# A change to a kernel

A Trainium2 kernel in Tile. Each change is traced through the code before it is run; then its result is given, and at the end why.

## The inputs

The reference program's inputs, by name, type and shape:

~~~text
x: float32 [8, 8, 256, 256]
L0_conv_fc0_w: float32 [4, 10, 4]
L0_conv_fc0_b: float32 [40]
L0_conv_w_w: float32 [4, 4, 10, 10]
L0_conv_w_b: float32 [4, 40]
L0_conv_sp_w1: float32 [4, 4, 10, 10, 12, 12, 2]
L0_conv_sp_w2: float32 [4, 4, 10, 10, 12, 12, 2]
L0_conv_betas: float32 [4, 4]
L0_conv_fc1_w: float32 [4, 128, 10]
L0_conv_fc1_b: float32 [512]
L0_conv_fc2_w: float32 [4, 2, 128]
L0_conv_fc2_b: float32 [8]
~~~

## The kernel

This version passes the check below. Lines that stand in the diff are not repeated here, as marked.

~~~python
from contextlib import ExitStack
import numpy as np
import concourse.bass as bass
import concourse.tile as tile
from concourse import mybir
from concourse.masks import make_identity
from concourse._compat import with_exitstack
F32 = mybir.dt.float32
AF = mybir.ActivationFunctionType
ALU = mybir.AluOpType
AX = mybir.AxisListType
PSUM = bass.MemoryType.PSUM
NB = 8
C = 8
HW = 256
NPIX = HW * HW
G = 4
WID = 10
NM = 12
HID = 128
EPS = 1e-5
# ... lines 22 to 79 stand in the diff
    def softplus(t, n, name):
        e = const.tile([128, n], F32, tag=f"{name}_e", name=f"{name}_e")
        nc.vector.tensor_scalar(e, t, -1.0, None, ALU.mult)
        nc.vector.tensor_tensor(e, e, t, ALU.max)
        nc.scalar.activation(e, e, AF.Exp, scale=-1.0)
        nc.vector.tensor_scalar(e, e, 1.0, None, ALU.add)
        nc.scalar.activation(e, e, AF.Ln)
        sp = const.tile([128, n], F32, tag=f"{name}_sp", name=f"{name}_sp")
        nc.vector.tensor_scalar(sp, t, 0.0, None, ALU.max)
        nc.vector.tensor_tensor(sp, sp, e, ALU.add)
        nc.vector.tensor_scalar(sp, sp, 1e-20, None, ALU.max)
        rs = const.tile([128, n], F32, tag=f"{name}_rs", name=f"{name}_rs")
        nc.vector.tensor_scalar(rs, sp, 1.1, None, ALU.mult)
# ... lines 93 to 111 stand in the diff
            nc.vector.bn_stats(st[:, i, :], c)
        mv = sb.tile([128, 2], F32, tag="mv", name=f"mv_{name}")
        nc.vector.bn_aggr(mv, st.rearrange("p n s -> p (n s)"))
        p = ps_a(f"p_st_{name}")
        mm(p[:, 0:1], grp, mv[:, 0:1], start=True, stop=True)
        mr = sb.tile([128, 2], F32, tag="mr", name=f"mr_{name}")
        nc.vector.tensor_copy(mr[:, 0:1], p[:, 0:1])
# ... lines 119 to 151 stand in the diff
                        xn[:, r + i // 2, 128 * (i % 2) : 128 * (i % 2 + 1)], ident,
                    )
                nc.vector.tensor_copy(
                    xt[:, :, r : r + 2, :], t.rearrange("p (r f c) -> p f r c", r=2, f=2)
                )
            for i in range(2):
                p = ps_a(f"p_a0_{b}_{half}_{i}")
                for f in range(2):
                    mm(p[:32, :], fw[:, f, :], xt[:, f, 4 * i : 4 * i + 4, :],
                       start=f == 0, stop=f == 1)
                r0 = 8 * half + 4 * i
                nc.vector.tensor_copy(
# ... lines 164 to 170 stand in the diff
                a0[:32, 8 * i : 8 * (i + 1), :].rearrange("p c r -> p (c r)"), ident[:32, :32],
# ... lines 172 to 195 stand in the diff
            )
        nc.vector.tensor_reduce(
# ... lines 198 to 237 stand in the diff
        return bt
# ... lines 239 to 260 stand in the diff
        nc.vector.tensor_tensor(f[:, 0], s[0][:, :, :, 0, :], s[1][:, :, :, 1, :], ALU.subtract)
        nc.vector.tensor_tensor(f[:, 1], s[0][:, :, :, 1, :], s[1][:, :, :, 0, :], ALU.add)
        for q in range(4):
            pq = slice(32 * q, 32 * q + 32)
            for z, slot, part, sign in ((0, 0, 0, 1.0), (0, 1, 1, 1.0), (1, 0, 1, -1.0), (1, 1, 0, 1.0)):
                k0 = 12 * slot + 3 * q
                dst = fz[z][pq, :, :, k0 : k0 + 3].rearrange("p o g k -> p k g o")
                if z == 0:
                    nc.vector.tensor_copy(dst, f[pq, part])
# ... lines 270 to 379 stand in the diff
            return act
        def second(rb, act, acc):
            for g in range(G):
# ... lines 383 to 398 stand in the diff
                        second(*late)
                        if late[0] == 15:
                            residual(t - 1, late[2])
                    late = (rb, act, acc)
            if t == 4:
                between()
        second(*late)
        residual(7, late[2])
        return x1
    def dilate(b, x1):
        mr = group_stats([x1[:, 1 + r, 1 : HW + 1] for r in range(16)], f"y{b}")
        for lo, hi in ((1, 113), (113, 128)):
            nc.sync.dma_start(x1[lo:hi, 0, 1 : HW + 1], x1[lo - 1 : hi - 1, 16, 1 : HW + 1])
            nc.sync.dma_start(x1[lo - 1 : hi - 1, 17, 1 : HW + 1], x1[lo:hi, 1, 1 : HW + 1])
        nc.vector.tensor_scalar(x1[:, 0, :], x1[:, 0, :], edge[:, 0:1], None, ALU.min)
# ... lines 414 to 420 stand in the diff
            nc.vector.tensor_tensor(o, m[:, 0:4], m[:, 1:5], ALU.max)
            nc.vector.tensor_tensor(o, o, m[:, 2:6], ALU.max)
            nc.vector.tensor_scalar(o, o, mr[:, 0:1], mr[:, 1:2], ALU.subtract, ALU.mult)
            nc.vector.tensor_scalar(o[:, :, 0:1], o[:, :, 0:1], PAD, None, ALU.max)
            nc.vector.tensor_scalar(o[:, :, HW - 1 : HW], o[:, :, HW - 1 : HW], PAD, None, ALU.max)
            if r == 0:
                nc.vector.tensor_scalar(o[:, 0, :], o[:, 0, :], edge[:, 2:3], None, ALU.max)
            if r == 12:
                nc.vector.tensor_scalar(o[:, 3, :], o[:, 3, :], edge[:, 3:4], None, ALU.max)
# ... lines 430 to 482 stand in the diff
        f = np.fft.fft2(v.astype(np.float64))[kx][:, :NM].reshape(2 * NM, 4, 3).transpose(1, 0, 2)
        xe[:, : 2 * NM, 0, :, :, 2 + j] = f.real[..., None]
# ... lines 485 to 527 stand in the diff
    }
def kernel(**inputs):
    import concourse.bacc as bacc
    from concourse.bass_utils import run_bass_kernel_spmd as run
    given = {k.replace("L0_conv_", ""): np.asarray(v) for k, v in inputs.items()}
    arrays = {f"in_{k}": np.ascontiguousarray(v) for k, v in {**_tables(), **_layout(**given)}.items()}
    n_img = given["x"].shape[0]
    nc = bacc.Bacc("TRN2", target_bir_lowering=False, num_devices=1)
    aps = {
        k[3:]: nc.dram_tensor(k, v.shape, mybir.dt.from_np(v.dtype), kind="ExternalInput").ap()
        for k, v in arrays.items()
    }
    out = nc.dram_tensor("out", (n_img, C, NPIX), F32, kind="ExternalOutput").ap()
    with tile.TileContext(nc) as tc:
        fno_dilate_kernel(tc, aps, out)
    r = run(nc, [arrays], core_ids=[0])
    return r.results[0]["out"].reshape(n_img, C, HW, HW)
~~~

## The check

Each version is built for the chip and then run in the instruction-level simulator with its race detector on. The run must end, and the outputs must be finite and agree with the reference within bounds. A version can fail by a data race, a semaphore race, a deadlock, NaN or inf, wrong values, a read of memory that it has not written, or a refusal by the build. The simulator fills memory that was never written with NaN and refuses most reads of bytes that still belong to an earlier tile. Tile gives a tile its slot at its first write; tiles of one tag take their slots in the order in which the code first writes them, while other ready work may be reordered; a deadlock over slots is found when the kernel is built.

## Change 1, to the kernel above

~~~diff
--- before.py
+++ after.py
@@ -22,58 +22,63 @@
 PAD = -2.0
 BIG = 3.0e38
 NBLK = 3
-BR = 86
-START = (0, 85, 170)
-CH = 4
-DR = 8
+NCH = 11
+NQ = 4
+CS = 2 * NCH
+PIX = 2 * HW
 @with_exitstack
 def fno_dilate_kernel(ctx: ExitStack, tc: tile.TileContext, a: dict, out: bass.AP):
     nc = tc.nc
     mm = nc.tensor.matmul
+    PE = mybir.EngineType.PE
     const = ctx.enter_context(tc.tile_pool(name="const", bufs=1))
     sb = ctx.enter_context(tc.tile_pool(name="sb", bufs=2))
-    ps = ctx.enter_context(tc.tile_pool(name="ps", bufs=2, space=PSUM))
+    ps = ctx.enter_context(tc.tile_pool(name="ps", bufs=4, space=PSUM))
     def ps_z(name):
-        return ps.tile([128, 2, 512], F32, tag="z", bufs=3, name=name)
+        return ps.tile([128, 2, 512], F32, tag="z", name=name)
     def ps_a(name):
-        return ps.tile([128, 512], F32, tag="a", bufs=2, name=name)
-    ps_t = ps_a
+        return ps_z(name)[:, 0, :]
+    def part(i):
+        return slice(32 * i, 32 * i + 32)
     def load(name, shape):
         t = const.tile(list(shape), F32, tag=f"c_{name}", name=f"c_{name}")
         nc.sync.dma_start(t, a[name])
         return t
     def load_x(b):
-        t = sb.tile([128, 4096], F32, tag="x", name=f"x_{b}")
+        t = sb.tile([128, 4096], F32, tag="x", bufs=1, name=f"x_{b}")
         nc.sync.dma_start(t, a["x"][b].rearrange("c (p f) -> (c p) f", p=16))
         return t
     x_tiles = {0: load_x(0)}
     ident = const.tile([128, 128], F32, tag="ident", name="ident")
     make_identity(nc, ident)
     grp = load("grp", (128, 128))
-    grpx = load("grpx", (128, 24))
     fw = load("fw", (128, 2, 32))
+    fw8 = load("fw8", (128, 8, 32))
     eh0 = load("eh0", (128, 3, 2, 32))
     xe = load("xe", (128, 6, G, 5))
     wext = const.tile([128, G, WID, 5], F32, tag="c_wext", name="c_wext")
     nc.sync.dma_start(wext.rearrange("p g o j -> p (g o j)"), a["wext"].partition_broadcast(128))
-    cosg = load("cosg", (128, NBLK * BR))
-    sing = load("sing", (128, NBLK * BR))
-    binv = load("binv", (128, HW))
-    eh = load("eh", (BR, 3, NBLK, 32))
+    cosg = load("cosg", (128, NBLK * NQ * CS))
+    sing = load("sing", (128, NBLK * NQ * CS))
+    binv = load("binv", (128, 4, HW))
+    eh_f = load("eh_f", (NQ * CS, 3, NBLK, 32))
+    eh_q = load("eh_q", (128, 3, NBLK, 32))
     beta_p = load("beta_p", (128, 4))
     beta_a = const.tile([128, 4 * G], F32, tag="c_beta_a", name="c_beta_a")
     nc.sync.dma_start(beta_a, a["beta"].partition_broadcast(128))
-    bias = load("bias", (128, 4))
-    fc0 = load("fc0", (128, 29))
-    wt = load("wt", (128, 4, 128))
+    bias3 = load("bias3", (128, 1))
+    fc0x = load("fc0x", (128, 6))
+    fc0c = load("fc0c", (128, 3))
+    wbd = load("wbd", (128, WID, G))
+    wbias = load("wbias", (1, 4, WID, G))
+    wt = load("wt", (128, 4, G, 32))
     w1 = load("w1", (128, NBLK, HID))
     w2 = load("w2", (128, G, 47))
     b2 = load("b2", (128, 1))
     edge = load("edge", (128, 4))
-    h = const.tile([128, BR * HW], F32, tag="h", name="h")
-    gz = [const.tile([128, CH, 128], F32, tag=f"gz{i}", name=f"gz{i}") for i in range(2)]
-    for t in gz:
-        nc.gpsimd.memset(t, 0.0)
+    h = const.tile([128, NCH, NQ, PIX], F32, tag="h", name="h")
+    for c in range(NCH):
+        nc.gpsimd.memset(h[:, c], 0.0)
     fz = [const.tile([128, WID, G, 32], F32, tag=f"fz{i}", name=f"fz{i}") for i in range(2)]
     for t in fz:
         nc.gpsimd.memset(t, 0.0)
@@ -93,19 +98,44 @@
         nc.vector.reciprocal(rs, rs)
         return sp, rs
     sp_p, rs_p = softplus(beta_p, 4, "bp")
-    _, rs_a = softplus(beta_a, 4 * G, "ba")
-    spb = const.tile([128, 4], F32, tag="spb", name="spb")
-    nc.vector.tensor_tensor(spb, sp_p, bias, ALU.mult)
-    for l in range(1, 4):
-        nc.vector.tensor_scalar(wt[:, l, :], wt[:, l, :], rs_p[:, l - 1 : l], None, ALU.mult)
+    sp_a, rs_a = softplus(beta_a, 4 * G, "ba")
+    io = const.tile([128, 4 * G], F32, tag="io", name="io")
+    nc.vector.tensor_copy(io[:, 0:4], sp_a[:, 0:4])
+    nc.vector.tensor_tensor(io[:, 4:12], sp_a[:, 4:12], rs_a[:, 0:8], ALU.mult)
+    nc.vector.tensor_copy(io[:, 12:16], rs_a[:, 8:12])
     nc.vector.tensor_scalar(w1, w1, sp_p[:, 3:4], None, ALU.mult)
     for g in range(G):
         nc.vector.tensor_scalar(w2[:, g, :], w2[:, g, :], rs_a[:, 12 + g : 13 + g], None, ALU.mult)
-    wc = const.tile([32, 128], F32, tag="wc", name="wc")
-    p = ps_a("p_wc")
-    mm(p[:29, :128], fc0, wt[:, 0, :], start=True, stop=True)
-    nc.vector.tensor_copy(wc[:29, :], p[:29, :128])
-    def group_stats(chunks, name, want_x=False):
+    wc = const.tile([128, 32], F32, tag="wc", name="wc")
+    p = ps_z("p_wc")
+    for g in range(G):
+        mm(p[32 * g : 32 * g + 6, 0, :32], fc0x[part(g), :], wt[part(g), 0, g, :], start=True, stop=True)
+    mm(p[:3, 1, : WID * G], fc0c, wbd.rearrange("p o g -> p (o g)"), start=True, stop=True)
+    nc.gpsimd.memset(wc, 0.0)
+    for g in range(G):
+        gs = slice(32 * g, 32 * g + 6)
+        nc.vector.tensor_scalar(wc[gs, :], p[gs, 0, :32], sp_p[gs, 0:1], None, ALU.mult)
+    cv = const.tile([3, WID, G], F32, tag="cv", name="cv")
+    nc.vector.tensor_tensor(
+        cv, p[:3, 1, : WID * G].rearrange("p (o g) -> p o g", o=WID),
+        sp_a[:3, 0:4].unsqueeze(1).to_broadcast([3, WID, G]), ALU.mult,
+    )
+    for l in range(3):
+        nc.vector.tensor_tensor(
+            fz[0][0:1, :, :, 24 + l], wbias[:, l],
+            sp_a[0:1, 4 * l : 4 * l + 4].unsqueeze(1).to_broadcast([1, WID, G]), ALU.mult,
+        )
+    nc.vector.tensor_tensor(fz[0][0:1, :, :, 24], fz[0][0:1, :, :, 24], cv[0:1], ALU.add)
+    nc.sync.dma_start(fz[0][24:25, :, :, 24], cv[1:2])
+    nc.sync.dma_start(fz[0][0:1, :, :, 28], cv[2:3])
+    nc.vector.tensor_tensor(
+        wt, wt, io.rearrange("p (l g) -> p l g", l=4).unsqueeze(3).to_broadcast([128, 4, G, 32]), ALU.mult,
+    )
+    nc.vector.tensor_tensor(
+        wext.rearrange("p g o j -> p g (o j)"), wext.rearrange("p g o j -> p g (o j)"),
+        io[:, 0:4].unsqueeze(2).to_broadcast([128, G, 5 * WID]), ALU.mult,
+    )
+    def group_stats(chunks, name):
         n = len(chunks)
         st = sb.tile([128, n, 6], F32, tag="bn", name=f"bn_{name}")
         for i, c in enumerate(chunks):
@@ -119,33 +149,25 @@
         d = sb.tile([128, 1], F32, tag="d", name=f"d_{name}")
         nc.vector.tensor_tensor(d, mv[:, 0:1], mr[:, 0:1], ALU.subtract)
         nc.vector.scalar_tensor_tensor(mv[:, 1:2], d, d, mv[:, 1:2], ALU.mult, ALU.add)
-        def finish(dst, lhs, m):
-            q = ps_a(f"p_sv_{name}_{m}")
-            mm(q[:m, 0:1], lhs, mv[:, 0:1], start=True, stop=True)
-            mm(q[:m, 1:2], lhs, mv[:, 1:2], start=True, stop=True)
-            nc.vector.tensor_copy(dst[:m, 0:1], q[:m, 0:1])
-            nc.vector.tensor_scalar(dst[:m, 1:2], q[:m, 1:2], EPS, None, ALU.add)
-            nc.scalar.activation(dst[:m, 1:2], dst[:m, 1:2], AF.Sqrt)
-            nc.vector.reciprocal(dst[:m, 1:2], dst[:m, 1:2])
-        finish(mr, grp, 128)
-        if not want_x:
-            return mr
-        mx = sb.tile([32, 2], F32, tag="mx", name=f"mx_{name}")
-        finish(mx, grpx, 24)
-        return mr, mx
+        q = ps_a(f"p_sv_{name}")
+        mm(q[:, 0:1], grp, mv[:, 1:2], start=True, stop=True)
+        nc.vector.tensor_scalar(mr[:, 1:2], q[:, 0:1], EPS, None, ALU.add)
+        nc.scalar.activation(mr[:, 1:2], mr[:, 1:2], AF.Sqrt)
+        nc.vector.reciprocal(mr[:, 1:2], mr[:, 1:2])
+        return mr
     def spectrum_x(b):
         x = x_tiles[b]
-        mr, mx = group_stats([x[:, 512 * i : 512 * (i + 1)] for i in range(8)], f"x{b}", True)
+        mr = group_stats([x[:, 512 * i : 512 * (i + 1)] for i in range(8)], f"x{b}")
         a0 = sb.tile([128, 128, 16], F32, tag="A", bufs=1, name=f"a0_{b}")
         for half in range(2):
-            xn = sb.tile([128, 8, HW], F32, tag="w", name=f"xn_{b}_{half}")
+            xn = sb.tile([128, 8, HW], F32, tag="ht", name=f"xn_{b}_{half}")
             nc.vector.tensor_scalar(
                 xn.rearrange("p r w -> p (r w)"), x[:, 2048 * half : 2048 * (half + 1)],
                 mr[:, 0:1], mr[:, 1:2], ALU.subtract, ALU.mult,
             )
-            xt = sb.tile([128, 2, 8, 128], F32, tag="w", name=f"xt_{b}_{half}")
+            xt = sb.tile([128, 2, 8, 128], F32, tag="ht", name=f"xt_{b}_{half}")
             for r in range(0, 8, 2):
-                t = ps_t(f"p_xt_{b}_{half}_{r}")
+                t = ps_a(f"p_xt_{b}_{half}_{r}")
                 for i in range(4):
                     nc.tensor.transpose(
                         t[:, 128 * i : 128 * (i + 1)],
@@ -164,7 +186,7 @@
                     a0[:32, :, r0 : r0 + 4], p[:32, :].rearrange("p (r c) -> p c r", r=4)
                 )
         x2 = sb.tile([128, C, 2, 32], F32, tag="xs", name=f"x2_{b}")
-        t = ps_t(f"p_x2_{b}")
+        t = ps_a(f"p_x2_{b}")
         for i in range(16):
             nc.tensor.transpose(
                 t[:, 32 * i : 32 * (i + 1)],
@@ -172,24 +194,21 @@
             )
         nc.vector.tensor_copy(x2.rearrange("p c f k -> p (c f k)"), t)
         p = ps_a(f"p_xs_{b}")
-        for q in range(4):
-            for part in range(2):
-                n = 0
-                for term in range(2):
-                    for f in range(2):
-                        mm(p[32 * q : 32 * q + 32, 24 * part : 24 * part + 24],
-                           eh0[:, spectrum_table(part, term), f, :],
-                           x2[:, :, f, 12 * term + 3 * q : 12 * term + 3 * q + 3],
-                           start=n == 0, stop=n == 3)
-                        n += 1
+        for k in range(2):
+            for n in range(4):
+                term, f = n // 2, n % 2
+                for q in range(4):
+                    mm(p[part(q), 24 * k : 24 * k + 24], eh0[:, spectrum_table(k, term), f, :],
+                       x2[:, :, f, 12 * term + 3 * q : 12 * term + 3 * q + 3],
+                       start=n == 0, stop=n == 3)
         xe4 = xe.rearrange("p (s k) g j -> p s g j k", s=2)
-        for part in range(2):
+        for k in range(2):
             nc.vector.tensor_copy(
-                xe4[:, part, :, 0:2, :],
-                p[:, 24 * part : 24 * part + 24].rearrange("p (g j k) -> p g j k", g=G, j=2),
+                xe4[:, k, :, 0:2, :],
+                p[:, 24 * k : 24 * k + 24].rearrange("p (g j k) -> p g j k", g=G, j=2),
             )
         bt = sb.tile([128, 2, 3, G, WID], F32, tag="B", bufs=1, name=f"B_{b}_0")
-        prod = sb.tile([128, 6, G, WID, 5], F32, tag="w", name=f"prod_{b}")
+        prod = sb.tile([128, 6, G, WID, 5], F32, tag="ht", name=f"prod_{b}")
         for i in range(6):
             nc.vector.tensor_tensor(
                 prod[:, i], wext, xe[:, i].unsqueeze(2).to_broadcast([128, G, WID, 5]), ALU.mult
@@ -198,40 +217,50 @@
             bt.rearrange("p s k g o -> p (s k g o)"),
             prod.rearrange("p i g o j -> p (i g o) j"), AX.X, ALU.add,
         )
-        return bt, mx
-    def spectrum_table(part, term):
-        return 0 if part == term else (1 if part == 0 else 2)
-    def spectrum_h(b, l, at_w):
-        rows = sb.tile([128, NBLK * WID, G, 32], F32, tag="big", bufs=1, name=f"AT_{b}_{l}")
-        for j0 in range(0, NBLK * WID, 4):
-            n = min(4, NBLK * WID - j0)
-            t = ps_t(f"p_at_{b}_{l}_{j0}")
-            for i in range(n):
-                nc.tensor.transpose(t[:BR, 128 * i : 128 * (i + 1)], at_w[:, :, j0 + i], ident)
-            dst = rows[:BR, j0 : j0 + n].rearrange("p j g k -> p (j g k)")
-            if (j0 // 4) % 2 == 0:
-                nc.vector.tensor_copy(dst, t[:BR, : 128 * n])
-            else:
-                nc.scalar.copy(dst, t[:BR, : 128 * n])
+        return bt, mr
+    def spectrum_table(k, term):
+        return 0 if k == term else (1 if k == 0 else 2)
+    def spectrum_h(b, l, at):
+        rows = sb.tile([128, NBLK * WID * 128], F32, tag="big", bufs=1, name=f"AT_{b}_{l}")
+        if l % 2 == 1:
+            view = rows.rearrange("p (i g k) -> p i g k", g=G, k=32)
+            for j0 in range(0, NBLK * WID, 8):
+                n = min(8, NBLK * WID - j0)
+                t = ps_z(f"p_at_{b}_{l}_{j0}")
+                for i in range(n):
+                    nc.tensor.transpose(
+                        t[: NQ * CS, i // 4, 128 * (i % 4) : 128 * (i % 4 + 1)],
+                        at[:, :, :, j0 + i], ident)
+                dst = rows[: NQ * CS, 128 * j0 : 128 * (j0 + n)]
+                src = t[: NQ * CS].rearrange("p u w -> p (u w)")[:, : 128 * n]
+                if (j0 // 8) % 2 == 0:
+                    nc.vector.tensor_copy(dst, src)
+                else:
+                    nc.scalar.copy(dst, src)
+            eh, m = eh_f, NQ * CS
+            read = lambda blk, k0: view[:m, WID * blk : WID * (blk + 1), :, k0 : k0 + 3]
+        else:
+            view = rows.rearrange("p (g i k) -> p i g k", g=G, k=32)
+            for i in range(4):
+                cut = at[:, NBLK * WID * i : NBLK * WID * (i + 1), :]
+                over = bass.AP(cut.tensor, cut.offset, [cut.ap[0], cut.ap[1], [1, 32]])
+                nc.vector.transpose(rows[:, 960 * i : 960 * (i + 1)].rearrange("p (i r) -> p i r", r=32), over)
+            eh, m = eh_q, 128
+            read = lambda blk, k0: view[:m, WID * blk : WID * (blk + 1), :, k0 : k0 + 3]
         p = ps_a(f"p_b_{b}_{l}")
-        for q in range(4):
-            for part in range(2):
-                n = 0
-                for term in range(2):
-                    for blk in range(NBLK):
-                        k0 = 12 * term + 3 * q
-                        mm(p[32 * q : 32 * q + 32, 120 * part : 120 * part + 120],
-                           eh[:, spectrum_table(part, term), blk, :],
-                           rows[:BR, WID * blk : WID * (blk + 1), :, k0 : k0 + 3],
-                           start=n == 0, stop=n == 2 * NBLK - 1)
-                        n += 1
+        for k in range(2):
+            for n in range(2 * NBLK):
+                term, blk = n // NBLK, n % NBLK
+                for q in range(4):
+                    mm(p[part(q), 120 * k : 120 * k + 120], eh[:, spectrum_table(k, term), blk, :],
+                       read(blk, 12 * term + 3 * q), start=n == 0, stop=n == 2 * NBLK - 1)
         bt = sb.tile([128, 2, 3, G, WID], F32, tag="B", bufs=1, name=f"B_{b}_{l}")
-        s = rs_a[:, 4 * (l - 1) : 4 * l]
-        for part in range(2):
+        s = io[:, 4 * l : 4 * l + 4]
+        for part_ in range(2):
             for k in range(3):
                 nc.vector.tensor_tensor(
-                    bt[:, part, k].rearrange("p g i -> p i g"),
-                    p[:, 120 * part : 120 * part + 120].rearrange(
+                    bt[:, part_, k].rearrange("p g i -> p i g"),
+                    p[:, 120 * part_ : 120 * part_ + 120].rearrange(
                         "p (i g k) -> p i g k", i=WID, g=G)[:, :, :, k],
                     s.unsqueeze(1).to_broadcast([128, WID, G]), ALU.mult,
                 )
@@ -239,22 +268,22 @@
     def load_sw(b, l):
         tiles = []
         for k in range(3):
-            t = sb.tile([128, G, 2 * WID, WID], F32, tag="sw", name=f"sw_{b}_{l}_{k}")
+            t = sb.tile([128, G, 2 * WID, WID], F32, tag="xs", name=f"sw_{b}_{l}_{k}")
             nc.sync.dma_start(t.rearrange("p g m i -> p (g m i)"), a["spw"][l, k])
             tiles.append(t)
         return tiles
     def mix(b, l, bt):
-        s = [sb.tile([128, 3, G, 2, WID], F32, tag="xs", name=f"S{i}_{b}_{l}") for i in range(2)]
+        s = [sb.tile([128, 3, G, 2, WID], F32, tag=f"S{i}", bufs=1, name=f"S{i}_{b}_{l}") for i in range(2)]
         sw = load_sw(b, l)
         for k in range(3):
-            for part in range(2):
-                pr = sb.tile([128, G, 2 * WID, WID], F32, tag="w", name=f"pr_{b}_{l}_{k}_{part}")
+            for k2 in range(2):
+                pr = sb.tile([128, G, 2 * WID, WID], F32, tag="ht", name=f"pr_{b}_{l}_{k}_{k2}")
                 nc.vector.tensor_tensor(
-                    pr, sw[k], bt[:, part, k].unsqueeze(2).to_broadcast([128, G, 2 * WID, WID]),
+                    pr, sw[k], bt[:, k2, k].unsqueeze(2).to_broadcast([128, G, 2 * WID, WID]),
                     ALU.mult,
                 )
                 nc.vector.tensor_reduce(
-                    s[part][:, k].rearrange("p g s o -> p (g s o)"),
+                    s[k2][:, k].rearrange("p g s o -> p (g s o)"),
                     pr.rearrange("p g m i -> p (g m) i"), AX.X, ALU.add,
                 )
         f = sb.tile([128, 2, 3, G, WID], F32, tag="F", bufs=1, name=f"F_{b}_{l}")
@@ -270,110 +299,127 @@
                 else:
                     nc.scalar.activation(dst, f[pq, part], AF.Copy, scale=sign)
     def rows_of(b, l):
-        gt = sb.tile([128, BR, 32], F32, tag="big", bufs=1, name=f"G_{b}_{l}")
+        even = l % 2 == 0
+        gt = sb.tile([128, NQ * CS, 32], F32, tag="big" if even else "A", bufs=1, name=f"G_{b}_{l}")
         nc.gpsimd.memset(gt[:, :, NBLK * WID :], 0.0)
         gv = gt[:, :, : NBLK * WID].rearrange("p r (n o) -> p o n r", n=NBLK)
+        m = NBLK * NQ * CS
         for o in range(0, WID, 2):
             p = ps_z(f"p_g_{b}_{l}_{o}")
             for u in range(2):
-                q = p[:, u, : NBLK * BR]
+                q = p[:, u, :m]
                 mm(q, fz[0][:, o + u].rearrange("p g k -> p (g k)"), cosg, start=True, stop=False)
                 mm(q, fz[1][:, o + u].rearrange("p g k -> p (g k)"), sing, start=False, stop=True)
-            src = p[:, :, : NBLK * BR].rearrange("p u (n r) -> p u n r", n=NBLK)
+            src = p[:, :, :m].rearrange("p u (n r) -> p u n r", n=NBLK)
             if (o // 2) % 2 == 0:
                 nc.vector.tensor_copy(gv[:, o : o + 2], src)
             else:
                 nc.scalar.copy(gv[:, o : o + 2], src)
-        return gt
-    def layer(b, l, gt, mx=None):
-        at_w = None
-        if l < 3:
-            at_w = sb.tile([128, BR, 32], F32, tag="A", bufs=1, name=f"A_{b}_{l}")
+        gt = gt.rearrange("p (f r) o -> p f r o", f=NQ)
+        if even:
+            return gt
+        z = sb.tile([128, NQ, CS, 32], F32, tag="big", bufs=1, name=f"Z_{b}_{l}")
+        for g in range(G):
+            for j in range(NQ):
+                nc.sync.dma_start(z[part(j), g], gt[part(g), j])
+        return z
+    def layer(b, l, z, mr=None):
+        at = None
+        if l == 1:
+            at = sb.tile([128, G * NBLK * WID + 1, 24], F32, tag="A", bufs=1, name=f"A_{b}_{l}")
+            nc.gpsimd.memset(at[:, :, CS:], 0.0)
+            nc.gpsimd.memset(at[:, G * NBLK * WID], 0.0)
+        elif l < 3:
+            at = sb.tile([128, NQ, CS, 32], F32, tag="A", bufs=1, name=f"A_{b}_{l}")
         ht = {}
-        def transform(r0, n):
-            for r in range(r0, r0 + n, 2):
-                if r % DR == 0:
-                    ht[0] = sb.tile([128, 2, DR, 128], F32, tag="w", name=f"ht_{b}_{l}_{r}")
-                t = ps_t(f"p_ht_{b}_{l}_{r}")
-                for i in range(4):
-                    c0 = (r + i // 2) * HW + 128 * (i % 2)
-                    nc.tensor.transpose(t[:, 128 * i : 128 * (i + 1)], h[:, c0 : c0 + 128], ident)
-                s = r % DR
-                nc.vector.tensor_copy(
-                    ht[0][:, :, s : s + 2, :], t.rearrange("p (r f c) -> p f r c", r=2, f=2)
-                )
-            r1 = r0 + n
-            if r1 % DR == 0 or r1 == BR:
-                m = DR if r1 % DR == 0 else BR % DR
-                p = ps_a(f"p_aw_{b}_{l}_{r1}")
-                for f in range(2):
-                    for g in range(G):
-                        gs = slice(32 * g, 32 * g + 32)
-                        mm(p[gs, : 32 * m], fw[:, f, :], ht[0][:, f, :m, gs],
-                           start=f == 0, stop=f == 1)
-                nc.vector.tensor_copy(
-                    at_w[:, r1 - m : r1, :].rearrange("p r c -> p (r c)"), p[:, : 32 * m]
-                )
-        lag = None
-        for k, r0 in enumerate(range(0, BR, CH)):
-            n = min(CH, BR - r0)
-            if l == 0:
-                xs = sb.tile([32, CH * HW], F32, tag="xs", name=f"xs_{b}_{k}")
-                for blk in range(NBLK):
-                    c0 = (START[blk] + r0) * HW
+        def turn(c):
+            if c % 2 == 0:
+                ht[0] = sb.tile([128, 2, NQ, 2, 8, 32], F32, tag="ht", name=f"ht_{b}_{l}_{c}")
+            nc.vector.transpose(
+                ht[0][:, c % 2].rearrange("p f s v i -> p (f s v i)"),
+                h[:, c].rearrange("p f w -> p (f w)"),
+            )
+            return (ht[0], c // 2, 2) if c % 2 == 1 else ((ht[0], c // 2, 1) if c == NCH - 1 else None)
+        def transform(t, d, n):
+            m = 2 * n * NBLK * WID
+            pair = [ps_z(f"p_d_{b}_{l}_{d}_{i}") for i in range(2)]
+            for v in range(8):
+                for f in range(NQ):
+                    for q in range(NQ):
+                        mm(pair[q // 2][part(f), q % 2, :m], fw8[part(q), v, :],
+                           t[part(q), :n, f, :, v, : NBLK * WID], start=v == 0, stop=v == 7)
+            for i in range(2):
+                src = pair[i][:, :, :m]
+                if l == 1:
+                    dst = at[:, : G * NBLK * WID].rearrange("p (q i) r -> p q i r", q=NQ)[
+                        :, 2 * i : 2 * i + 2, :, 4 * d : 4 * d + 2 * n]
+                    src = src.rearrange("p q (r i) -> p q i r", i=NBLK * WID)
+                else:
+                    dst = at[:, 2 * i : 2 * i + 2, 4 * d : 4 * d + 2 * n, : NBLK * WID]
+                    src = src.rearrange("p q (r i) -> p q r i", i=NBLK * WID)
+                if i == 0:
+                    nc.vector.tensor_copy(dst, src)
+                else:
+                    nc.scalar.copy(dst, src)
+        if l == 0:
+            for c in range(NCH):
+                for g in range(G):
                     nc.sync.dma_start(
-                        xs[8 * blk : 8 * blk + 8, : n * HW], a["x"][b][:, c0 : c0 + n * HW]
-                    )
-                nc.sync.dma_start(xs[24:29, : n * HW], a["grid"][:, r0 * HW : (r0 + n) * HW])
-                nc.vector.tensor_scalar(
-                    xs[:24, : n * HW], xs[:24, : n * HW], mx[:24, 0:1], mx[:24, 1:2],
-                    ALU.subtract, ALU.mult,
-                )
-            z = gz[k % 2]
-            for g in range(G):
-                gs = slice(32 * g, 32 * g + 32)
-                nc.gpsimd.tensor_copy(z[gs, :n, gs], gt[gs, r0 : r0 + n, :])
-            p = ps_z(f"p_z_{b}_{l}_{k}")
-            for i in range(n // 2):
-                c0 = 2 * i * HW
-                if l == 0:
-                    mm(p[:, i, :], wc[:29, :], xs[:29, c0 : c0 + 2 * HW], start=True, stop=False)
-                else:
-                    mm(p[:, i, :], wt[:, l, :], h[:, r0 * HW + c0 : r0 * HW + c0 + 2 * HW],
-                       start=True, stop=False)
-                for r in range(2):
-                    mm(p[:, i, HW * r : HW * (r + 1)], z[:, 2 * i + r, :], binv,
-                       start=False, stop=r == 1)
-            dst = h[:, r0 * HW : (r0 + n) * HW]
-            src = p[:, : n // 2, :].rearrange("p i w -> p (i w)")
+                        h[32 * g : 32 * g + 6, c].rearrange("p f w -> p (f w)"), a["xp"][b, c, g])
+                hc = h[:, c].rearrange("p f w -> p (f w)")
+                nc.vector.tensor_scalar(hc, hc, mr[:, 0:1], mr[:, 1:2], ALU.subtract, ALU.mult)
+        ready = []
+        with tc.manual_schedule(engines={PE}):
+            for c in range(NCH):
+                pair = [ps_z(f"p_z_{b}_{l}_{c}_{i}") for i in range(2)]
+                for f in range(NQ):
+                    for q in range(NQ):
+                        o = pair[q // 2][part(f), q % 2, :]
+                        if l == 0:
+                            k = slice(32 * q, 32 * q + 6)
+                            mm(o, wc[k, :], h[k, c, f, :], start=True, stop=False)
+                        else:
+                            g = q if l % 2 == 0 else f
+                            mm(o, wt[part(q), l, g, :], h[part(q), c, f, :], start=True, stop=False)
+                for s in range(2):
+                    for f in range(NQ):
+                        for q in range(NQ):
+                            mm(pair[q // 2][part(f), q % 2, HW * s : HW * (s + 1)],
+                               z[part(q), f, 2 * c + s, :], binv[part(q), l, :],
+                               start=False, stop=s == 1)
+                for i in range(2):
+                    dst = h[:, c, 2 * i : 2 * i + 2, :]
+                    if l < 3:
+                        nc.scalar.activation(dst, pair[i], AF.Silu)
+                    elif i == 0:
+                        nc.vector.tensor_scalar(dst, pair[i], bias3, None, ALU.add)
+                    else:
+                        nc.scalar.activation(dst, pair[i], AF.Identity, bias=bias3)
+                if l < 3:
+                    ready.append(turn(c))
+                    if c >= 2 and ready[c - 2] is not None:
+                        transform(*ready[c - 2])
             if l < 3:
-                nc.scalar.activation(dst, src, AF.Silu, bias=spb[:, l : l + 1], scale=sp_p[:, l : l + 1])
-                if lag is not None:
-                    transform(*lag)
-                lag = (r0, n)
-            elif k % 2 == 0:
-                nc.vector.tensor_scalar(dst, src, bias[:, 3:4], None, ALU.add)
-            else:
-                nc.scalar.activation(dst, src, AF.Identity, bias=bias[:, 3:4])
-        if l < 3:
-            transform(*lag)
-        return at_w
+                for r in ready[-2:]:
+                    if r is not None:
+                        transform(*r)
+        return at
     def head(b, between):
-        x = x_tiles[b]
         x1 = sb.tile([128, 18, HW + 2], F32, tag="big", bufs=1, name=f"x1_{b}")
         nc.gpsimd.memset(x1[:, 0:1, :], -BIG)
         nc.gpsimd.memset(x1[:, 17:18, :], -BIG)
         nc.gpsimd.memset(x1[:, 1:17, 0:1], -BIG)
         nc.gpsimd.memset(x1[:, 1:17, HW + 1 : HW + 2], -BIG)
+        nc.sync.dma_start(
+            x1[:, 1:17, 1 : HW + 1], a["x"][b].rearrange("c (p r w) -> (c p) r w", p=16, r=16))
         def first(t, rb):
-            row = 16 * rb + 2 * t
-            blk = 0 if row + 1 < START[0] + BR else (1 if row + 1 < START[1] + BR else 2)
-            c0 = (row - START[blk]) * HW
-            act = sb.tile([128, G, 512], F32, tag="w", name=f"act_{b}_{t}_{rb}")
+            n = 16 * t + rb
+            c, blk, j = n // 12, n % 12 // 4, n % 4
+            act = sb.tile([128, G, 512], F32, tag="ht", name=f"act_{b}_{t}_{rb}")
             pair = [ps_z(f"p_fc1_{b}_{t}_{rb}_{i}") for i in range(2)]
             for g in range(G):
                 gs = slice(32 * g, 32 * g + 32)
-                mm(pair[g // 2][:, g % 2, :], w1[gs, blk, :], h[gs, c0 : c0 + 512],
+                mm(pair[g // 2][:, g % 2, :], w1[gs, blk, :], h[gs, c, j, :],
                    start=True, stop=True)
             for i in range(2):
                 nc.scalar.activation(act[:, 2 * i : 2 * i + 2, :], pair[i], AF.Silu)
@@ -383,16 +429,14 @@
                 mm(acc[32 * g : 32 * g + 32, :], w2[:, g, 15 - rb : 47 - rb], act[:, g, :],
                    start=rb == 0, stop=rb == 15)
         def residual(t, acc):
+            y = x1[:, 1 + 2 * t : 3 + 2 * t, 1 : HW + 1]
             nc.vector.scalar_tensor_tensor(
-                x1[:, 1 + 2 * t : 3 + 2 * t, 1 : HW + 1],
-                acc.rearrange("p (r w) -> p r w", r=2), b2,
-                x[:, 512 * t : 512 * (t + 1)].rearrange("p (r w) -> p r w", r=2),
-                ALU.add, ALU.add,
+                y, acc.rearrange("p (r w) -> p r w", r=2), b2, y, ALU.add, ALU.add,
             )
         late = None
         for t in range(8):
             acc = ps_a(f"p_fc2_{b}_{t}")
-            with tc.manual_schedule(engines={mybir.EngineType.PE}):
+            with tc.manual_schedule(engines={PE}):
                 for rb in range(16):
                     act = first(t, rb)
                     if late is not None:
@@ -414,7 +458,7 @@
         nc.vector.tensor_scalar(x1[:, 17, :], x1[:, 17, :], edge[:, 1:2], None, ALU.min)
         y = out[b].rearrange("c (p f) -> (c p) f", p=16)
         for r in range(0, 16, 4):
-            m = sb.tile([128, 6, HW], F32, tag="w", name=f"m_{b}_{r}")
+            m = sb.tile([128, 6, HW], F32, tag="ht", name=f"m_{b}_{r}")
             nc.vector.tensor_tensor(m, x1[:, r : r + 6, 0:HW], x1[:, r : r + 6, 1 : HW + 1], ALU.max)
             nc.vector.tensor_tensor(m, m, x1[:, r : r + 6, 2 : HW + 2], ALU.max)
             o = sb.tile([128, 4, HW], F32, tag="xs", name=f"o_{b}_{r}")
@@ -430,53 +474,63 @@
             nc.vector.tensor_tensor(o, o, x1[:, 1 + r : 5 + r, 1 : HW + 1], ALU.add)
             nc.sync.dma_start(y[:, HW * r : HW * (r + 4)], o.rearrange("p r w -> p (r w)"))
     def prologue(b):
-        bt, mx = spectrum_x(b)
+        bt, mr = spectrum_x(b)
         mix(b, 0, bt)
-        return mx
+        return mr
     n_img = a["x"].shape[0]
-    mx = {0: prologue(0)}
+    mr = {0: prologue(0)}
     for b in range(n_img):
         if b + 1 < n_img:
             x_tiles[b + 1] = load_x(b + 1)
-        at_w = layer(b, 0, rows_of(b, 0), mx[b])
+        at_w = layer(b, 0, rows_of(b, 0), mr[b])
         for l in range(1, 4):
             mix(b, l, spectrum_h(b, l, at_w))
             at_w = layer(b, l, rows_of(b, l))
         def between():
             if b + 1 < n_img:
-                mx[b + 1] = prologue(b + 1)
+                mr[b + 1] = prologue(b + 1)
         x1 = head(b, between)
         dilate(b, x1)
 def _angle(n):
     return 2.0 * np.pi * (np.asarray(n, np.int64) % HW) / HW
+def _row_of():
+    rows = np.full((NBLK, NQ, NCH, 2), -1)
+    for n in range(HW // 2):
+        c, blk, j = n // 12, n % 12 // 4, n % 4
+        rows[blk, j, c] = 16 * (n % 16) + 2 * (n // 16) + np.arange(2)
+    return rows
 def _tables():
     f32 = np.float32
     w, ky = np.arange(HW), np.arange(NM)
     kx = np.concatenate([np.arange(NM), np.arange(HW - NM, HW)])
+    row_of = _row_of()
+    real = row_of >= 0
     fw = np.zeros((HW, 32))
     fw[:, :NM] = np.cos(_angle(np.outer(w, ky)))
     fw[:, NM : 2 * NM] = -np.sin(_angle(np.outer(w, ky)))
+    fw8 = np.tile(fw.reshape(8, 32, 32).transpose(1, 0, 2), (4, 1, 1))
     fw = fw.reshape(2, 128, 32).transpose(1, 0, 2)
     rows = np.zeros((3, HW, 32))
     rows[0, :, : 2 * NM] = np.cos(_angle(np.outer(w, kx)))
     rows[1, :, : 2 * NM] = np.sin(_angle(np.outer(w, kx)))
     rows[2] = -rows[1]
     eh0 = rows.reshape(3, 2, 128, 32).transpose(2, 0, 1, 3)
-    eh = np.stack([rows[:, s : s + BR] for s in START], 2).transpose(1, 0, 2, 3).copy()
-    eh[0, :, 1:] = 0.0
-    cosg, sing = np.zeros((4, 32, NBLK, BR)), np.zeros((4, 32, NBLK, BR))
-    for n, s in enumerate(START):
-        ang = _angle(np.outer(kx, s + np.arange(BR)))
-        cosg[:, : 2 * NM, n], sing[:, : 2 * NM, n] = np.cos(ang), np.sin(ang)
-    binv = np.zeros((G, 32, HW))
+    eh = np.where(real[None, ..., None], rows[:, row_of], 0.0).reshape(3, NBLK, NQ, CS, 32)
+    eh = eh.transpose(2, 3, 0, 1, 4)
+    eh_q = np.zeros((NQ, 32, 3, NBLK, 32))
+    eh_q[:, :CS] = eh
+    line = np.linspace(0.0, 1.0, HW).astype(f32)
+    cosg, sing = np.zeros((4, 32) + row_of.shape), np.zeros((4, 32) + row_of.shape)
+    ang = _angle(kx[:, None, None, None, None] * row_of)
+    cosg[:, : 2 * NM], sing[:, : 2 * NM] = np.where(real, np.cos(ang), 0.0), np.where(real, np.sin(ang), 0.0)
+    cosg[0, 2 * NM] = np.where(real, line[row_of], 0.0)
+    binv = np.zeros((4, 32, 4, HW))
     c = np.where(ky == 0, 1.0, 2.0)[:, None] / NPIX
-    binv[:, :NM] = c * np.cos(_angle(np.outer(ky, w)))
-    binv[:, NM : 2 * NM] = -c * np.sin(_angle(np.outer(ky, w)))
-    line = np.linspace(0.0, 1.0, HW).astype(f32)
-    grid = np.zeros((5, BR, HW))
-    for n, s in enumerate(START):
-        grid[n] = line[s : s + BR, None]
-    grid[3], grid[4] = line, 1.0
+    binv[:, :NM] = (c * np.cos(_angle(np.outer(ky, w))))[None, :, None]
+    binv[:, NM : 2 * NM] = (-c * np.sin(_angle(np.outer(ky, w))))[None, :, None]
+    for l in range(3):
+        binv[:, 2 * NM + l, l] = 1.0
+    binv[:, 2 * NM + 4, 0] = line
     planes = [np.broadcast_to(line[:, None], (HW, HW)), np.broadcast_to(line, (HW, HW)), np.ones((HW, HW))]
     xe = np.zeros((4, 32, 2, 3, G, 5))
     for j, v in enumerate(planes):
@@ -485,43 +539,52 @@
         xe[:, : 2 * NM, 1, :, :, 2 + j] = f.imag[..., None]
     p = np.arange(128)
     grp = (p[:, None] // 32 == p // 32) / 32.0
-    grpx = (p[:, None] // 32 == (np.arange(24) % 8) // 2) / 32.0
     edge = np.zeros((128, 4))
     top, bottom = p % 16 == 0, p % 16 == 15
     edge[:, 0], edge[:, 1] = np.where(top, -BIG, BIG), np.where(bottom, -BIG, BIG)
     edge[:, 2], edge[:, 3] = np.where(top, PAD, -BIG), np.where(bottom, PAD, -BIG)
     tables = {
-        "fw": fw, "eh0": eh0, "eh": eh, "cosg": cosg.reshape(128, -1), "sing": sing.reshape(128, -1),
-        "binv": binv.reshape(128, HW), "grid": grid.reshape(5, -1), "xe": xe.reshape(128, 6, G, 5),
-        "grp": grp, "grpx": grpx, "edge": edge,
+        "fw": fw, "fw8": fw8, "eh0": eh0, "eh_f": eh.reshape(NQ * CS, 3, NBLK, 32),
+        "eh_q": eh_q.reshape(128, 3, NBLK, 32), "cosg": cosg.reshape(128, -1),
+        "sing": sing.reshape(128, -1), "binv": binv.reshape(128, 4, HW),
+        "xe": xe.reshape(128, 6, G, 5), "grp": grp, "edge": edge,
     }
     return {k: np.ascontiguousarray(v, f32) for k, v in tables.items()}
 def _layout(x, fc0_w, fc0_b, w_w, w_b, sp_w1, sp_w2, betas, fc1_w, fc1_b, fc2_w, fc2_b):
     z = lambda *s: np.zeros(s, np.float32)
-    fc0, wt, bias, beta_p = z(128, 29), z(128, 4, 128), z(128, 4), z(128, 4)
+    fc0x, fc0c, wbd, wt = z(128, 6), z(128, 3), z(128, WID, G), z(128, 4, G, 32)
+    bias3, beta_p, wbias = z(128, 1), z(128, 4), z(1, 4, WID, G)
     w1, w2, b2 = z(128, NBLK, HID), z(HID, G, 47), z(128, 1)
+    wbias[0] = w_b.reshape(4, G, WID).transpose(0, 2, 1)
     for g in range(G):
         beta_p[32 * g : 32 * g + 32] = betas[:, g]
-        bias[32 * g + 30, 3] = 1.0
+        bias3[32 * g + 30] = 1.0
         w1[32 * g + 30] = fc1_b[HID * g : HID * (g + 1)]
+        s = slice(32 * g, 32 * g + WID)
+        fc0c[s, 0], fc0c[s, 1], fc0c[s, 2] = fc0_b[WID * g : WID * (g + 1)], fc0_w[g, :, 2], fc0_w[g, :, 3]
+        wbd[s, :, g] = w_w[0, g].T
         for blk in range(NBLK):
+            o = slice(WID * blk, WID * (blk + 1))
             s = slice(32 * g + WID * blk, 32 * g + WID * (blk + 1))
-            fc0[s, 8 * blk + 2 * g : 8 * blk + 2 * g + 2] = fc0_w[g, :, 0:2]
-            fc0[s, 24 + blk] = fc0_w[g, :, 2]
-            fc0[s, 27] = fc0_w[g, :, 3]
-            fc0[s, 28] = fc0_b[WID * g : WID * (g + 1)]
-            wt[s, :, s] = w_w[:, g].transpose(2, 0, 1)
-            bias[s] = w_b[:, WID * g : WID * (g + 1)].T
+            fc0x[s, 2 * blk : 2 * blk + 2] = fc0_w[g, :, 0:2]
+            bias3[s, 0] = w_b[3, WID * g : WID * (g + 1)]
             w1[s, blk] = fc1_w[g].T
+            for q in range(NQ):
+                wt[32 * q + WID * blk : 32 * q + WID * (blk + 1), :, g, o] = w_w[:, g].transpose(2, 0, 1)
         w2[:, g, 15], w2[:, g, 31] = fc2_w[g, 0], fc2_w[g, 1]
     b2[:, 0] = np.repeat(fc2_b, 16)
     spw = z(4, 3, 4, 32, G, 2, WID, WID)
     for n, w in enumerate((sp_w1, sp_w2)):
         v = w.reshape(4, G, WID, WID, NM, 4, 3, 2).transpose(0, 6, 5, 4, 1, 7, 3, 2)
         spw[:, :, :, NM * n : NM * (n + 1)] = v
+    rows = np.where(_row_of() < 0, 0, _row_of()).transpose(2, 0, 1, 3)
+    xp = x.reshape(-1, G, 2, HW, HW)[:, :, :, rows]
+    xp = xp.transpose(0, 3, 1, 4, 2, 5, 6, 7)
     return {
         "x": np.ascontiguousarray(x).reshape(x.shape[0], C, NPIX),
-        "fc0": fc0, "wt": wt, "bias": bias, "beta_p": beta_p, "w1": w1, "w2": w2, "b2": b2,
+        "xp": np.ascontiguousarray(xp).reshape(x.shape[0], NCH, G, 6, NQ * PIX),
+        "fc0x": fc0x, "fc0c": fc0c, "wbd": wbd, "wbias": wbias, "wt": wt, "bias3": bias3,
+        "beta_p": beta_p, "w1": w1, "w2": w2, "b2": b2,
         "beta": np.ascontiguousarray(betas).reshape(1, 16),
         "wext": np.concatenate([fc0_w, fc0_b.reshape(G, WID, 1)], 2).reshape(1, 200),
         "spw": spw.reshape(4, 3, 128, -1),
~~~

### Trace

1. Hunks in order.
 - Constants: 11 chunks, 4 quarters, CS = 22, PIX = 512. Pool `ps` gets bufs=4; `ps_z` loses its own bufs; `ps_a` becomes `ps_z(name)[:, 0, :]`, so tag "a" vanishes. `x` gets bufs=1. New tables; `h` becomes [128,11,4,512].
 - Weight folding: `io`, `wc`, `cv`, `fz[0]` rows 24 and 28, scaled `wt` and `wext`.
 - `group_stats`: the `mx` result is dropped.
 - `spectrum_x`: tag "w" becomes "ht"; matmul loops are reordered.
 - `spectrum_h`: PE transposes for odd l, Vector transposes with an overlapping view for l=2.
 - `mix`: `sw` moves to tag "xs", S tiles get their own tags, `pr` uses "ht".
 - `rows_of`, `layer`: group and quarter swap per layer; PE is manually scheduled.
 - `head`: x1 is loaded from DRAM, `act` uses "ht", the `h` index is new.
 - `dilate`, the driver and the host tables: renamed tags and matching layouts.

2. SBUF space, in bytes per partition.
 - h 90112, x1 in "big" 18592, x 16384, "A" 11616 (121·24·4).
 - "ht" 2·16384 = 32768, "xs" 2·4096 = 8192, S0 and S1 1920, B and F 1920, fz 10240.
 - Statistics tiles about 960.
 - Constants: ident and grp 1024, fw and fw8 1280, eh0 768, xe 480, wext 800, cosg and sing 2112, binv 4096, both eh 2304, wbd 160, wbias 640, wt 2048, w1 1536, w2 768, the rest about 900; near 18912.
 - The sum is about 211616. The Trainium skill gives about 208 KiB usable, 212992. It fits, narrowly.

3. PSUM space. A tile is [128,2,512] F32, 4096 bytes, two banks. Four buffers take all eight banks and no other tag exists. It fits, and every PSUM user now shares one sequence of four slots.

4. Does the group/quarter swap keep indices straight? Layer 0 reads h with group on partitions (q) and quarter free (f), and writes `pair[q // 2][part(f), q % 2]`, giving quarter on partitions and group free. `transform` swaps again, so `at` after layer 0 has (group, k) on partitions and (quarter, row) free; the PE transpose yields 88 rows, matching `eh_f`. Layer 1 picks `g = f`, and its z is moved by `z[part(j), g]` from `gt[part(g), j]`: consistent. Layer 1's `at` has (quarter, k) on partitions, and the Vector 32×32 transpose gives (quarter, row), matching `eh_q`. Layer 3 ends with group on partitions, as `h[gs, c, j, :]` in `head` expects. Indices agree.

5. Does the overlapping read run off written memory? Row i starts at 24·i and spans 32 elements. The last, i = 119, ends at 119·24+32 = 2888, below 121·24 = 2904. Columns 22 and 23 and row 120 are memset. The surplus rows 22 to 31 meet zeros in `eh_q` and are finite. Closed.

6. Do row tiles collide in PSUM? In `layer` and `transform`, row tile q writes only bank q of the pair; f picks the quadrant. In `p_wc`, g writes rows and quadrant g of one bank, so the quadrants differ; the Trainium skill measures collisions per bank and quadrant. The `start` flag also clears per bank and quadrant, so no partial sum is lost.

7. Slots inside `layer`. Chunk c takes two z slots, `transform` two more, all evacuated by Vector or Scalar. "ht" for c=2 opens while pair (0,1) is live; `transform` of that pair runs at c=3, before c=4 asks for another. No cycle.

8. Slots in `head` without `between`. PE order is first(t,0), second(t-1,15), first(t,1), second(t,0). At most one or two accumulators and one pair are live, four slots. "ht" holds the late `act` and the new one, two slots. It advances.

9. Slots in `head` with `between` at t = 4: can prologue(b+1) finish while `late` is (15, act(4,15), acc(4))?
 - `act` for (4,15) holds one of two "ht" slots until `second(*late)` reads it. That call sits in the t=5 block, after `act = first(t, rb)` with rb = 0.
 - act(4,14) is freed by second(4,14) in the t=4 block, so `xn` of half 0 takes that slot.
 - `xt` of half 0 is the next "ht" tile. `xn` is still being read by the transposes that feed `xt`, so `xt` needs the slot of act(4,15).
 - Its release needs second(4,15) on PE. Inside `manual_schedule(engines={PE})` PE keeps code order, so first(5,0)'s matmuls come earlier.

10. Can first(5,0)'s matmuls go ahead of the prologue? They write `p_fc1_{b}_5_0_0` and `_1`, tag "z". The prologue's tiles are now also tag "z": `p_st`, `p_sv`, four `p_xt`, two `p_a0` per half, `p_x2`, `p_xs`. Tiles of one tag are first written in code order, and these all stand before first(5,0).
 - acc(4) holds one slot, leaving three. `p_xt` for r = 0, 2, 4 fill them; each is released only by the `tensor_copy` into `xt[:, :, r : r + 2, :]`, and `xt` has no slot.
 - The `p_xt` for r = 6 then has no slot, and `p_a0` reads `xt` itself. So fc1(5,0) never reaches its turn.
 - The cycle is: `xt` waits for act(4,15), that waits for second(4,15), that waits behind first(5,0), that waits for z slots behind `p_xt`, and `p_xt` waits for `xt`.

11. Does the version before show the same cycle? There, fc1 used tag "z" with bufs=3 and the prologue used tag "a". first(5,0) could take z slots with the prologue still pending, then second(4,15) freed act(4,15). Merging the tags removes that escape. Could the last `second(*late)` call after the loop help? It handles (7,15) only. Could x loading free anything? It touches neither tag.

12. Condition: `between` acts only when `b + 1 < n_img`. The driver is built around several images. With two or more, the cycle forms on any schedule for b = 0, and it is found at build time. Values, reads and space otherwise traced clean. The forecast is a slot deadlock.

Verdict before the run: it deadlocks (chance of passing: 7 in 100).

### Result

The version deadlocked.

~~~text
DeadlockException: Deadlock detected!
Tile x_2_7724 (needed by I-7725, InstDMACopy from kernel.py::49) is waiting for a slot of tag 'x' of pool 'sb' (bufs=1); all of that tag's slots are held by x_1_392.
Tile G_1_0_7726 (needed by I-7727, InstMemset from kernel.py::304) is waiting for a slot of tag 'big' of pool 'sb' (bufs=1); all of that tag's slots are held by x1_0_5729.
Tile xt_1_0_6821 (needed by I-6827, InstTensorCopy from kernel.py::176) is waiting for a slot of tag 'ht' of pool 'sb' (bufs=2); all of that tag's slots are held by act_0_4_15_6781, xn_1_0_6819.
Tile p_xt_1_0_6_6840 (needed by I-6841, InstMatmult from kernel.py::172) is waiting for a slot of tag 'z' of pool 'ps' (bufs=4); all of that tag's slots are held by p_fc2_0_4_6582, p_xt_1_0_0_6822, p_xt_1_0_2_6828, p_xt_1_0_4_6834.
If the tiles on a line above must be live at the same time, raise bufs= for their tag or give some of them another tag.
  line 604, in kernel: with tile.TileContext(nc) as tc:
~~~

## Trying a fix

Steps 9 and 10 found this cycle. The message's `xt_1_0_6821` lacks an "ht" slot beside `act_0_4_15_6781` and `xn_1_0_6819`; `p_xt_1_0_6_6840` faces three earlier `p_xt` tiles and `p_fc2_0_4_6582`. A repair must issue `second` for (4,15) before `between()`.

~~~diff
--- before.py
+++ after.py
@@ -446,4 +446,7 @@
                     late = (rb, act, acc)
             if t == 4:
+                second(*late)
+                residual(t, late[2])
+                late = None
                 between()
         second(*late)
~~~

`second(4, 15)` no longer stands behind `first(5, 0)`, so `act_0_4_15` and, through `residual(4)`, `p_fc2_0_4` are released whatever the prologue does. `late = None` prevents a second accumulation, and the t=5 loop skips it. No tile or byte is added. The "x" and "big" waits look like followers of the stall. The remaining risk is a fault in values or reads that the build failure hid. Chance of passing: 84 in 100.

The patched version passed the check.

The run confirms that finishing (4,15) before `between()` opens the cycle; the patched version was not run on a chip. It cures the fault for the check, and gives up the lead of `first(5, 0)` over `second` for (4,15). "A repair must issue `second`" is too strong: keeping the prologue's PSUM tiles off fc1's tag, as before the change, would break this cycle too.

## Why change 1 failed

Tiles of one tag are first written in the order of the code, a rule that the check's text states. Code order on PE inside `manual_schedule` then ties the late `second` to fc1's turn in that tag. Before the change, fc1 drew on `z` with bufs=3 and the prologue on `a`, so neither could hold the other's PSUM slots. The `x` and `big` lines of the message are downstream waits, which the passing run bears out.

On a chip. The build stops while the instructions are being ordered, so no program exists and nothing reaches a chip.

The trace in hindsight. Steps 9 and 10 decided it, and they hold.

Step 1's "`fz[0]` rows 24 and 28" is wrong, though the failure does not turn on it: the code writes partition 0 of `fz[0]` at last indices 24, 25, 26 and 28, and partition 24 at last index 24.

Step 12 left the image count open; `x_2` in the message shows at least three images. The patched version keeps step 2's tiles and built, so they fit.

To carry over. When two tags are merged into one, follow the work issued between a tile's write and its last use (here `between`), and check whether that work needs the tile's slot while the use that frees it now queues behind that work's tiles in the shared tag.
